# A change to a kernel

A Trainium2 kernel in raw Bass. Each change is traced through the code before it is run; then its result is given, and at the end why.

## The inputs

The reference program's inputs, by name, type and shape:

~~~text
x: float32 [3125, 256]
src: int32 [50000]
dst: int32 [50000]
edge_attr_64: float32 [50000, 64]
L0_gnn_W1: float32 [256, 256]
L0_gnn_b1: float32 [256]
L0_gnn_W2: float32 [256, 256]
L0_gnn_b2: float32 [256]
L0_gnn_W3: float32 [256, 256]
L0_gnn_b3: float32 [256]
L1_gnn_Wv: float32 [256, 256]
L1_gnn_bv: float32 [256]
L1_gnn_wq: float32 [256]
L1_gnn_bq: float32 []
L1_gnn_wk: float32 [256]
L1_gnn_bk: float32 []
L2_gnn_eps: float32 []
L2_gnn_ee_w1: float32 [64, 256]
L2_gnn_ee_b1: float32 [256]
L2_gnn_ee_w2: float32 [256, 256]
L2_gnn_ee_b2: float32 [256]
L2_gnn_w1: float32 [256, 1024]
L2_gnn_b1: float32 [1024]
L2_gnn_g1: float32 [1024]
L2_gnn_be1: float32 [1024]
L2_gnn_w2: float32 [1024, 1024]
L2_gnn_b2: float32 [1024]
L2_gnn_g2: float32 [1024]
L2_gnn_be2: float32 [1024]
L2_gnn_w3: float32 [1024, 256]
L2_gnn_b3: float32 [256]
L2_gnn_bn_g: float32 [256]
L2_gnn_bn_b: float32 [256]
L3_gnn_W1: float32 [256, 256]
L3_gnn_a1_src: float32 [256]
L3_gnn_a1_dst: float32 [256]
L3_gnn_b1: float32 [256]
L3_gnn_W2: float32 [256, 256]
L3_gnn_a2_src: float32 [256]
L3_gnn_a2_dst: float32 [256]
L3_gnn_b2: float32 [256]
~~~

## The kernel

This version passes the check below. Parts that the changes do not touch are left out, as marked.

~~~python
import numpy as np
from contextlib import ExitStack
import concourse.bass as bass
from concourse import mybir
F32 = mybir.dt.float32
F16 = mybir.dt.float16
BF16 = mybir.dt.bfloat16
I32 = mybir.dt.int32
ALU = mybir.AluOpType
ACT = mybir.ActivationFunctionType
AX = mybir.AxisListType
N, D, E, EDIM, HID = 3125, 256, 50000, 64, 1024
P = 125
NB = N // P
NPAIR = E // (2 * P)
PAD = 128
LO = 2048.0
BIG = 1e30
LN_EPS = 1e-5
SLOPE = 0.2
GB = 5
NG = NB // GB
CENTER = 1562
TAKEN = []
class Core:
    pass
def sb_of(nc, ctx):
    return lambda name, shape, dt: ctx.enter_context(nc.sbuf_tensor(name, shape, dt))
def sem_of(nc, ctx):
    def sem(name):
        TAKEN.append(nc.alloc_semaphore(name))
        return TAKEN[-1]
    return sem
def recycle(nc):
    nc.clear_and_free_semaphores(TAKEN)
    TAKEN.clear()
    nc.all_engine_barrier()
def row_bcast(vec, parts, n):
    return bass.AP(vec.tensor, vec.offset, [[0, parts], [1, n]])
def stage_windows(nc, k, dst):
    with ExitStack() as ctx:
        sb, sem = sb_of(nc, ctx), sem_of(nc, ctx)
        H = NPAIR // 2
        pairs_i = sb("pairs_i", [H, 2, 2 * P], I32)
        pairs = sb("pairs", [H, 2, 2 * P], F32)
        ext = sb("ext", [H, 4], F32)
        diag = sb("diag", [H, 4, H], F32)
        ones = sb("ones_w", [H, NB], F32)
        blk_lo = sb("blk_lo", [NB, 1], F32)
        blk_hi = sb("blk_hi", [NB, 1], F32)
        pair_id = sb("pair_id", [NB, 2, H], F32)
        meets = sb("meets", [NB, 2, H], F32)
        cand = sb("cand", [NB, 2, 2, H], F32)
        lohi = sb("lohi", [NB, 2], F32)
        lohi_i = sb("lohi_i", [NB, 2], I32)
        s_in, s_tab, s_diag, s_row, s_win, s_out = (sem(x) for x in (
            "w_in", "w_tables", "w_diag", "w_rows", "w_windows", "w_out"))
        rows = k.ps[0:NB, 0, 0:4 * H].rearrange("p (s h) -> p s h", s=4)
        with nc.Block() as block:
            @block.sync
            def _(sp):
                sp.dma_start(pairs_i[:], dst.rearrange("(p a e) -> p a e", a=2, e=2 * P)).then_inc(s_in, 16)
# ... lines 63 to 69 stand in the diff
                pool.memset(k.src_iota[:], 9999.0)
                pool.drain()
                pool.iota(k.src_iota[:, :, 0:P], pattern=[[P, NB], [1, P]], base=-CENTER, channel_multiplier=0,
                          allow_small_or_imprecise_dtypes=True)
                pool.iota(k.dst_iota[:], pattern=[[1, P]], base=0, channel_multiplier=0,
                          allow_small_or_imprecise_dtypes=True)
                pool.iota(blk_lo[:], pattern=[[0, 1]], base=0, channel_multiplier=P,
                          allow_small_or_imprecise_dtypes=True)
                pool.iota(blk_hi[:], pattern=[[0, 1]], base=P, channel_multiplier=P,
                          allow_small_or_imprecise_dtypes=True)
                pool.iota(pair_id[:], pattern=[[1, 2], [2, H]], base=1, channel_multiplier=0,
                          allow_small_or_imprecise_dtypes=True)
                pool.memset(k.ident[:], 0.0)
                pool.drain()
                pool.affine_select(out=k.ident[:], in_=k.ident[:], compare_op=ALU.not_equal, fill=1.0, base=0,
                                   pattern=[[-1, 128]], channel_multiplier=1)
                pool.drain().then_inc(s_tab, 1)
# ... lines 87 to 92 stand in the diff
                dve.tensor_reduce(ext[:, 0:2], pairs[:], AX.X, ALU.min)
                dve.tensor_reduce(ext[:, 2:4], pairs[:], AX.X, ALU.max)
                dve.wait_ge(s_tab, 1)
                dve.tensor_copy(k.ident16[:], k.ident[0:P, 0:P])
                dve.drain()
                for s in range(4):
                    dve.tensor_scalar(diag[:, s, :], k.ident[0:H, 0:H], ext[:, s:s + 1], None, ALU.mult)
                dve.drain().then_inc(s_diag, 1)
                dve.wait_ge(s_row, 1)
                dve.tensor_scalar(meets[:], rows[:, 2:4, :], blk_lo[:, 0:1], None, ALU.is_ge)
                dve.drain()
                dve.scalar_tensor_tensor(meets[:], rows[:, 0:2, :], blk_hi[:, 0:1], meets[:], ALU.is_lt, ALU.mult)
                dve.drain()
                dve.scalar_tensor_tensor(cand[:, 0], pair_id[:], float(NPAIR + 1), meets[:], ALU.subtract, ALU.mult)
                dve.tensor_tensor(cand[:, 1], pair_id[:], meets[:], ALU.mult)
                dve.drain()
                dve.tensor_reduce(lohi[:, 0:1], cand[:, 0], AX.XY, ALU.min)
                dve.tensor_reduce(lohi[:, 1:2], cand[:, 1], AX.XY, ALU.max)
                dve.drain()
                dve.tensor_scalar(lohi[:, 0:1], lohi[:, 0:1], float(NPAIR), float(NPAIR - 1), ALU.add, ALU.min)
                dve.drain()
                dve.scalar_tensor_tensor(lohi[:, 1:2], lohi[:, 0:1], 1.0, lohi[:, 1:2], ALU.add, ALU.max)
                dve.drain()
                dve.tensor_copy(lohi_i[:], lohi[:])
                dve.drain().then_inc(s_win, 1)
            @block.tensor
            def _(pe):
                pe.wait_ge(s_diag, 1)
                for s in range(4):
                    mm = pe.matmul(rows[:, s, :], ones[:, :], diag[:, s, :], start=(s == 0), stop=True,
                                   skip_group_check=True)
                mm.then_inc(s_row, 1)
def stage_edges(nc, k, srcT, dstT, eaT, ee_w1, ee_b1):
    SCALE = 16.0
    B_HI, B_LO = EDIM, 96
    with ExitStack() as ctx:
        sb, sem = sb_of(nc, ctx), sem_of(nc, ctx)
        ids_i = sb("ids_i", [P, 2, 2 * NPAIR], I32)
        src_f = sb("src_f", [P, 2 * NPAIR], F32)
        dst_f = sb("dst_f", [P, 2 * NPAIR], F32)
        dst_blk = sb("dst_blk", [P, P], F16)
        src_hot = sb("src_hot", [P, 2, NB, PAD], F16)
        dst_hot = sb("dst_hot", [P, 2, P], F16)
        sum_hot = sb("sum_hot", [P, 2, P], F16)
        ea = sb("ea", [128, 2, 2 * P], F32)
        f_hilo = sb("f_hilo", [128, 2, P], F16)
        f_low = sb("f_low", [B_LO + 1, 2, P], F16)
        w_in = sb("w_in_e", [128, 2, D], F32)
        w_hi = sb("w_hi_e", [128, D], F16)
        w_low = sb("w_low_e", [128, D], F16)
        r_hi = sb("r_hi", [P, 2, D + 1], F16)
        r_lo = sb("r_lo", [P, 2, D], F16)
        zero = sb("zero_e", [P, 512], F16)
        a_out = sb("a_out", [128, N], F16)
# ... lines 147 to 154 stand in the diff
        s_seen, s_ready = sem("e_seen"), sem("e_ready")
        mlp = k.ps[0:P, 7, :].rearrange("p (i f) -> p i f", i=2)
# ... lines 157 to 168 stand in the diff
        def dram(t, b):
            return t[b] if isinstance(b, int) else t[bass.ds(b, 1)].rearrange("a p n -> (a p) n")
        with nc.Block() as block:
            @block.sync
            def _(sp):
                sp.dma_start(ids_i[:, 0], srcT).then_inc(s_ids, 16)
                sp.dma_start(ids_i[:, 1], dstT).then_inc(s_ids, 16)
                for half in range(2):
                    sp.dma_start(w_in[half * EDIM:(half + 1) * EDIM, 0, :], ee_w1).then_inc(s_w, 16)
# ... lines 178 to 187 stand in the diff
                        sp.wait_ge(s_fhi, t * 2 + 2)
                        sp.wait_ge(s_ea, t * 16 + 16)
# ... lines 190 to 199 stand in the diff
                    pool.wait_ge(s_store, b * 32 + 32)
                    pool.sem_inc(s_free, 1)
                    pool.wait_ge(s_masks, b + 1)
                    pool.sem_inc(s_seen, 1)
                    pool.dma_start(dram(k.m_dram, b), m_out[:]).then_inc(s_mstore, 16)
                    pool.wait_ge(s_mstore, b * 16 + 16)
                    pool.sem_inc(s_mfree, 1)
            @block.vector
            def _(dve):
                dve.memset(w_in[EDIM:128, 1, :], 0.0)
                dve.drain().then_inc(s_set, 1)
                dve.memset(zero[:], 0.0)
                dve.memset(r_hi[:, :, D:D + 1], 1.0)
                dve.memset(f_low[B_HI:B_LO], 1.0)
                dve.memset(f_low[B_LO:B_LO + 1], 1.0 / LO)
                dve.tensor_scalar(dst_blk[:], k.dst_iota[0:P], float(-CENTER), None, ALU.add)
                dve.wait_ge(s_ids, 32)
                dve.tensor_scalar(src_f[:], ids_i[:, 0], float(-CENTER), None, ALU.add)
                dve.tensor_scalar(dst_f[:], ids_i[:, 1], float(-CENTER), None, ALU.add)
                dve.wait_ge(s_w, 64)
                dve.tensor_copy(w_hi[:], w_in[:, 0, :])
                dve.tensor_scalar(w_in[EDIM:128, 1, :], w_in[EDIM:128, 1, :], SCALE, None, ALU.mult)
                dve.drain()
                dve.tensor_tensor(w_in[0:EDIM, 0, :], w_in[0:EDIM, 0, :], w_hi[0:EDIM], ALU.subtract)
                dve.tensor_copy(w_low[EDIM:128], w_in[EDIM:128, 1, :])
                dve.drain()
                dve.tensor_scalar(w_low[0:EDIM], w_in[0:EDIM, 0, :], LO, None, ALU.mult)
                dve.tensor_tensor(w_in[B_LO:B_LO + 1, 1, :], w_in[B_LO:B_LO + 1, 1, :], w_low[B_LO:B_LO + 1], ALU.subtract)
# ... lines 228 to 247 stand in the diff
                            dve.tensor_scalar(dst_hot[:, i, :], dst_blk[:], dst_f[:, bass.ds(j * 2 + i, 1)], None, ALU.is_equal)
                            dve.tensor_scalar(src_hot[:, i], k.src_iota[0:P], src_f[:, bass.ds(j * 2 + i, 1)], None,
                                              ALU.is_equal).then_inc(s_hot, 1)
                        dve.wait_ge(s_rhi, t + 1)
                        dve.scalar_tensor_tensor(r_lo[:], mlp[:], 0.0, r_hi[:, :, 0:D], ALU.max,
                                                 ALU.subtract).then_inc(s_rlo, 1)
# ... lines 254 to 270 stand in the diff
                masks(NB - 1)
            @block.scalar
# ... lines 273 to 300 stand in the diff
            @block.tensor
# ... lines 302 to 308 stand in the diff
                pe.sem_inc(s_fhi, 4)
                pe.sem_inc(s_free, 1)
                pe.sem_inc(s_mfree, 1)
# ... lines 312 to 333 stand in the diff
                                mm = pe.matmul(chunk(c), src_hot[:, i, c, :], dst_hot[:, i, :], start=False, stop=False,
                                               skip_group_check=True)
                            mm.then_inc(s_used[i], 1)
                        pe.wait_ge(s_rlo, t + 1)
                        pe.wait_ge(s_sumhot, t + 2)
                        for i in range(2):
                            pe.matmul(esum, sum_hot[:, i, :], r_hi[:, i, :], start=False, stop=False,
                                      skip_group_check=True)
# ... lines 342 to 347 stand in the diff
    with eng.Fori(1, NG) as it:
        for i in range(GB):
            step(it * GB + i, i)
    for i in range(tail):
        step(NB + i, i)
def at(s, lag, first=0):
    return not isinstance(s, int) or first <= s - lag < NB
def slot(s, lag, i):
    return (i - lag) % GB
BANK3 = (0, 1, 0, 1, 2)
def split(dve, hi, lo, x2048):
    dve.tensor_scalar(hi, x2048, 1.0 / LO, None, ALU.mult)
    dve.drain()
    return dve.scalar_tensor_tensor(lo, hi, -LO, x2048, ALU.mult, ALU.add)
def stage_first_split(nc, k, x, parts):
    with ExitStack() as ctx:
        sb, sem = sb_of(nc, ctx), sem_of(nc, ctx)
        g = sb("first_g", [P, 2, D], F32)
        s_x, s_deg, s_root = sem("f_x"), sem("f_deg"), sem("f_root")
        with nc.Block() as block:
            @block.sync
            def _(sp):
                sp.dma_start(k.xs[:], x.rearrange("(b p) d -> p b d", p=P)).then_inc(s_x, 16)
            @block.scalar
            def _(act):
                act.wait_ge(s_deg, 1)
                act.activation(k.dinv[:], k.deg1[:], ACT.Sqrt).then_inc(s_root, 1)
            @block.vector
            def _(dve):
                dve.tensor_scalar(k.deg1[:], k.deg[:], 1.0, None, ALU.add).then_inc(s_deg, 1)
                dve.wait_ge(s_root, 1)
                dve.reciprocal(k.dinv[:], k.dinv[:])
                dve.drain()
                dve.tensor_scalar(k.dinv_lo[:], k.dinv[:], LO, None, ALU.mult)
                dve.wait_ge(s_x, 16)
                dve.drain()
                with dve.Fori(0, NB) as b:
                    dve.tensor_scalar(g[:, 0, :], k.xs[:, bass.ds(b, 1), :].rearrange("p a d -> p (a d)"),
                                      k.dinv_lo[:, bass.ds(b, 1)], None, ALU.mult)
                    dve.drain()
                    out = parts[:, bass.ds(b, 1), :].rearrange("p a d -> p (a d)")
                    split(dve, out[:, 0:D], out[:, D:2 * D], g[:, 0, :])
                    dve.drain()
def blk(t, b):
    if isinstance(b, int):
        return t[:, b, :]
    return t[:, bass.ds(b, 1), :].rearrange("p a n -> p (a n)")
def col(t, b):
    return t[:, b:b + 1] if isinstance(b, int) else t[:, bass.ds(b, 1)]
def stage_aggregate(nc, k, name, parts, finish, w, bias, out_parts=None, rb1=None, eps=None):
    gin = finish == "gin"
    with ExitStack() as ctx:
        sb0, sem0 = sb_of(nc, ctx), sem_of(nc, ctx)
        sb = lambda n, s, d: sb0(f"{name}_{n}", s, d)
        sem = lambda n: sem0(f"{name}_{n}")
# ... lines 403 to 410 left out
        s_a = [sem(f"a{i}") for i in range(GB)]
        s_w, s_agg, s_zlo, s_z, s_tr, s_zt, s_y, s_post = (sem(x) for x in (
            "w", "agg", "zlo", "z", "tr", "zt", "y", "post"))
        ps_t = k.ps[:, 6, 0:2 * P].rearrange("p (h n) -> p h n", h=2)
        ps_y = k.ps[0:P, 7, 0:D]
        nw = 2
        if gin:
# ... lines 418 to 421 left out
            s_e = [sem(f"e{i}") for i in range(GB)]
            s_er = sem("er")
            nw = 4
        with nc.Block() as block:
            @block.sync
            def _(sp):
# ... lines 428 to 436 left out
                with sp.Fori(1, NG) as it:
                    for i in range(GB):
                        b = it * GB + i
                        sp.wait_ge(s_agg, it * GB + (i - GB + 1))
                        sp.dma_start(a_ring[:, i, :], k.a_dram[bass.ds(b, 1)].rearrange("a p n -> (a p) n")).then_inc(s_a[i], 16)
                        if gin:
                            sp.wait_ge(s_er, it * GB + (i - GB + 1))
                            sp.dma_start(e_in[:, i, :], k.e_dram[bass.ds(b, 1)].rearrange("a p n -> (a p) n")).then_inc(s_e[i], 16)
            @block.tensor
            def _(pe):
                pe.wait_ge(s_w, 16 * nw)
                def step(s, i, it=None):
                    if at(s, 0):
                        pe.wait_ge(s_a[i], 16 if it is None else it * 16 + 16)
                        bank = BANK3[i]
                        for c in range(NB):
                            pe.matmul(k.ps[0:P, bank, :], a_ring[0:P, i, c * P:(c + 1) * P], parts[:, c, :],
                                      start=(c == 0), stop=False)
                        pe.matmul(k.ps[0:P, bank, :], k.ident16[:], blk(parts, s), start=False,
                                  stop=True).then_inc(s_agg, 1)
                    if at(s, 1):
                        j = slot(s, 1, i)
                        pe.wait_ge(s_z, s)
                        if not isinstance(s, int) or s >= 2:
# ... lines 461 to 465 left out
                    if at(s, 2):
                        j = slot(s, 2, i)
                        pe.wait_ge(s_zt, s - 1)
                        if not isinstance(s, int) or s >= 3:
# ... lines 470 to 481 left out
            def _(act):
                def step(s, i):
                    if at(s, 0):
                        act.wait_ge(s_agg, s + 1)
                        act.mul(z_lo[:, i, :], k.ps[0:P, BANK3[i], D:2 * D], 1.0 / LO).then_inc(s_zlo, 1)
                    if at(s, 1):
                        act.wait_ge(s_tr, s)
                        if not isinstance(s, int) or s >= GB + 1:
                            act.wait_ge(s_y, s - GB)
                        act.copy(zt[:, slot(s, 1, i)], ps_t).then_inc(s_zt, 1)
                in_steps(act, step, 1)
            @block.vector
            def _(dve):
# ... lines 495 to 499 left out
                def step(s, i, it=None):
                    if at(s, 0):
# ... lines 502 to 505 left out
                        dve.tensor_tensor(z[:, i, :], k.ps[0:P, BANK3[i], 0:D], z_lo[:, i, :],
                                          ALU.add).then_inc(s_z, 1)
                    if at(s, 2):
                        b = s - 2
                        dve.wait_ge(s_y, s - 1)
                        if gin:
                            dve.scalar_tensor_tensor(t[:], blk(k.xs, b), eps1[:, 0:1], z[:, slot(s, 2, i), :],
                                                     ALU.mult, ALU.add)
                            dve.scalar_tensor_tensor(g[:], brow[:], col(k.deg1, b), ps_y, ALU.mult,
# ... lines 515 to 519 left out
                        dve.scalar_tensor_tensor(t[:], ps_y, col(k.dinv, b), brow[:], ALU.mult,
                                                 ALU.add).then_inc(s_post, 1)
                        dve.drain()
                        if finish == "gcn":
                            dve.tensor_scalar(g[:], t[:], 0.0, col(k.dinv_lo, b), ALU.max, ALU.mult)
# ... lines 525 to 539 left out
def stage_project(nc, k, name, source, norm, w=None, bias=None, wq=None, wk=None, bq=None, bk=None, parts=None):
    project = w is not None
    with ExitStack() as ctx:
        sb0, sem0 = sb_of(nc, ctx), sem_of(nc, ctx)
        sb = lambda n, s, d: sb0(f"{name}_{n}", s, d)
        sem = lambda n: sem0(f"{name}_{n}")
# ... lines 546 to 553 left out
        s_w, s_x, s_tr, s_xt, s_y, s_h, s_var, s_root = (sem(x) for x in (
            "w", "x", "tr", "xt", "y", "h", "var", "root"))
        ps_t = [k.ps[:, m, 0:2 * P].rearrange("p (h n) -> p h n", h=2) for m in range(3)]
        ps_y = [k.ps[0:P, 3 + m, 0:D] for m in range(3)]
# ... lines 558 to 560 left out
        with nc.Block() as block:
# ... lines 562 to 573 left out
            def _(act):
# ... lines 575 to 579 left out
                def step(s, i):
                    act.wait_ge(s_tr, s + 1)
                    act.copy(xt[:, i], ps_t[BANK3[i]]).then_inc(s_xt, 1)
                in_steps(act, step, 0)
            @block.tensor
            def _(pe):
# ... lines 586 to 588 left out
                def step(s, i):
# ... lines 590 to 595 left out
                    if at(s, 1):
                        j = slot(s, 1, i)
                        pe.wait_ge(s_xt, s)
                        if not isinstance(s, int) or s >= 3:
# ... lines 600 to 605 left out
            def _(dve):
# ... lines 607 to 618 left out
                def step(s, i):
                    if at(s, 0):
                        if norm:
                            dve.tensor_scalar(blk(k.xs, s), blk(k.xs, s), col(k.mean, s), col(k.rstd, s),
                                              ALU.subtract, ALU.mult)
                            dve.drain()
                        if project:
                            if not isinstance(s, int) or s >= GB:
                                dve.wait_ge(s_tr, s - GB + 1)
                            dve.tensor_scalar(xin[:, i, :], blk(source, s), 1.0, None, ALU.mult).then_inc(s_x, 1)
                        if parts is not None:
                            dve.tensor_scalar(g[:], blk(k.xs, s), LO, None, ALU.mult)
# ... lines 631 to 634 left out
                    if project and at(s, 2):
# ... lines 636 to 639 left out
                        if bias is None:
                            dve.tensor_scalar(h, ps_y[BANK3[j]], 1.0, None, ALU.mult).then_inc(s_h, 1)
# ... lines 642 to 644 left out
                        for v in range(2):
                            dve.tensor_tensor(prod[:, v, :], h, wqk[:, v, :], ALU.mult)
# ... lines 647 to 655 left out
                if project:
                    dve.tensor_scalar(k.q_slope[:], k.q[:], SLOPE, None, ALU.mult)
def stage_attention(nc, k, name, finish, bias=None):
# ... lines 659 to 661 left out
    with ExitStack() as ctx:
        sb0, sem0 = sb_of(nc, ctx), sem_of(nc, ctx)
        sb = lambda n, s, d: sb0(f"{name}_{n}", s, d)
        sem = lambda n: sem0(f"{name}_{n}")
# ... lines 666 to 681 left out
        s_cnt = [sem(f"cnt{n}") for n in range(NG)]
        s_mask = [sem(f"mask{n}") for n in range(NG)]
        s_w, s_max, s_qmax, s_tr, s_diag, s_bc, s_r, s_e, s_x, s_p, s_pv, s_out, s_set = (sem(v) for v in (
            "w", "max", "qmax", "tr", "diag", "bc", "r", "e", "x", "p", "pv", "out", "set"))
        def spread(r):
            return (k.ps[0:P, 5 + 2 * r, 0:4 * P].rearrange("p (j n) -> p j n", j=4),
                    k.ps[0:P, 6, r * P:(r + 1) * P])
        def piece(dram, g, n):
            src = dram[g * GB:(g + 1) * GB] if isinstance(g, int) else dram[bass.ds(g * GB, GB)]
# ... lines 691 to 699 left out
        def groups(eng, body):
            body(0, True, False)
            with eng.Fori(1, NG - 1) as g:
                body(g, False, False)
            body(NG - 1, False, True)
        with nc.Block() as block:
# ... lines 706 to 727 left out
            def _(act):
                act.preload_act_table(ACT.Exp)
                def body(g, first, last):
# ... lines 731 to 733 left out
                    for r in range(2):
                        many, one = spread(r)
                        act.copy(rrow[:, r, 0:4, :], many)
                        act.copy(rrow[:, r, 4, :], one)
# ... lines 738 to 748 left out
            def _(dve):
                dve.memset(ones[:], 1.0)
                dve.tensor_scalar(kslope[:], k.kk[:], SLOPE, None, ALU.mult)
# ... lines 752 to 763 left out
                def of_group(tile, g):
                    return tile[:, g * GB:(g + 1) * GB] if isinstance(g, int) else tile[:, bass.ds(g * GB, GB)]
                def limits(g):
# ... lines 767 to 773 left out
                    dve.tensor_scalar(tops[:], top[:], SLOPE, None, ALU.mult)
# ... lines 775 to 777 left out
                    dve.tensor_tensor(rcol[:, 0, :], of_group(k.kk, g), top[:], ALU.subtract)
                    dve.tensor_tensor(rcol[:, 1, :], of_group(kslope, g), top[:], ALU.subtract)
                    dve.drain()
                    for r in range(2):
                        dve.tensor_tensor(diag[:, r], k.ident[0:P, 0:P].unsqueeze(1).to_broadcast([P, GB, P]),
                                          rcol[:, r, :].unsqueeze(2).to_broadcast([P, GB, P]), ALU.mult)
                    dve.drain().then_inc(s_diag, 1)
                def take(g):
                    dve.wait_ge(s_pv, g * NB + NB)
                    dve.tensor_scalar(den[:], k.ps[0:P, 0:GB, D], 1e-30, None, ALU.max)
# ... lines 788 to 790 left out
                    for j in range(GB):
                        other = blk(k.xs, g * GB + j) if finish == "res" else brow[:]
                        dve.scalar_tensor_tensor(t[:, j, :], k.ps[0:P, j, 0:D], den[:, j:j + 1], other, ALU.mult,
                                                 ALU.add).then_inc(s_out, 1)
                def settle(g, j):
# ... lines 796 to 805 left out
                    else:
                        dve.tensor_scalar(blk(k.xs, b), t[:, j, :], 1.0, None, ALU.mult)
                        dve.bn_stats(blk(k.stats, b), t[:, j, :])
                def body(g, first, last):
                    for c in range(NB):
# ... lines 811 to 824 left out
                        dve.scalar_tensor_tensor(p[:, p_slot(c)], x[:], 1.0, chunk(counts, c), ALU.min,
                                                 ALU.mult).then_inc(s_p, 1)
# ... lines 827 to 843 left out
            def _(pe):
                pe.wait_ge(s_set, 1)
                def turn(g):
                    pe.wait_ge(s_qmax, g + 1)
                    if not isinstance(g, int) or g >= 1:
# ... lines 849 to 853 left out
                def rows(g):
                    pe.wait_ge(s_diag, g + 1)
                    for r in range(2):
                        many, one = spread(r)
                        pe.matmul(many, ones[:], diag[:, r, 0:4, :], start=True, stop=True, skip_group_check=True)
                        mm = pe.matmul(one, ones[:], diag[:, r, 4, :], start=True, stop=True, skip_group_check=True)
                    mm.then_inc(s_bc, 1)
                def body(g, first, last):
                    for c in range(NB):
                        pe.wait_ge(s_p, g * NB + (c + 1))
                        for j in range(GB):
                            if c == 0 and not first:
                                pe.wait_ge(s_out, (g - 1) * GB + (j + 1))
                            mm = pe.matmul(k.ps[0:P, j, 0:D + 1], p[:, p_slot(c), j, :], k.h[:, c, :],
# ... lines 868 to 876 left out
def stage_mlp(nc, k, w):
    KH = HID // 128
    with ExitStack() as ctx:
        sb, sem = sb_of(nc, ctx), sem_of(nc, ctx)
# ... lines 881 to 896 left out
        s_w, s_in, s_tr0, s_ht = sem("m_w"), sem("m_in"), sem("m_tr0"), sem("m_ht")
        s_mm = [sem("m_mm1"), sem("m_mm2"), sem("m_mm3")]
        s_var = [sem("m_var1"), sem("m_var2"), sem("m_var3")]
        s_root = [sem("m_root1"), sem("m_root2"), sem("m_root3")]
        s_scale = [sem("m_scale1"), sem("m_scale2")]
        s_un = [sem("m_un1"), sem("m_un2")]
        s_tr = [sem("m_tr1"), sem("m_tr2")]
        s_ut = [sem("m_ut1"), sem("m_ut2")]
        s_read = [sem("m_read1"), sem("m_read2"), sem("m_read3")]
        ps_h = k.ps[:, 0, 0:2 * P].rearrange("p (h n) -> p h n", h=2)
        ps_m = [k.ps[0:P, 1:3, :], k.ps[0:P, 3:5, :]]
        ps_3 = k.ps[0:P, 7, 0:D]
        ps_u = k.ps[:, 5:7, 0:4 * P].rearrange("p m (c n) -> p m c n", c=4)
        with nc.Block() as block:
            @block.sync
            def _(sp):
# ... lines 913 to 915 left out
                for n, v in enumerate(("b1", "b2")):
                    sp.dma_start(rows[:, n, :], row_bcast(w[v], P, HID)).then_inc(s_w, 16)
                for n, v in enumerate(("b3", "bn_g", "bn_b")):
                    sp.dma_start(rows3[:, n, :], row_bcast(w[v], P, D)).then_inc(s_w, 16)
                for n, v in enumerate(("g1", "be1", "g2", "be2")):
                    with nc.allow_non_contiguous_dma(reason="4 vectors of 1024"):
                        sp.dma_start(cols[:, n, :], w[v].rearrange("(c p) -> p c", p=128)).then_inc(s_w, 16)
            def blocks(eng, before, part):
                before()
                part(0, True, False)
                with eng.Fori(1, NB - 1) as b:
# ... lines 927 to 929 left out
            def _(pe):
# ... lines 931 to 968 left out
                def part(b, begin, end):
                    if not isinstance(b, int) or b >= 2:
# ... lines 971 to 977 left out
                    if not begin:
                        pe.wait_ge(s_ut[0], b * KH + KH)
                        turn(1, b - 1)
                        if not isinstance(b, int) or b >= 2:
# ... lines 982 to 989 left out
            def _(act):
                act.preload_act_table(ACT.Sqrt)
                act.wait_ge(s_w, 16 * 12)
                def head(b):
                    act.wait_ge(s_tr0, b + 1)
                    act.copy(ht[:], ps_h).then_inc(s_ht, 1)
# ... lines 996 to 998 left out
                def hidden(l, b):
                    root(l, b)
                    act.wait_ge(s_scale[l], b + 1)
                    act.activation(un[:, l, :], u[:, l, :], ACT.Identity, bias=rs[:, l, 1:2],
                                   scale=rs[:, l, 0:1]).then_inc(s_un[l], 1)
                def turned(l, b):
                    for c in range(KH):
                        if c % 4 == 0:
                            act.wait_ge(s_tr[l], b * 2 + (c // 4 + 1))
                        act.activation(ut[:, l, c, :], ps_u[:, c // 4, c % 4, :], ACT.Relu,
                                       bias=cols[:, 2 * l + 1, c:c + 1],
                                       scale=cols[:, 2 * l, c:c + 1]).then_inc(s_ut[l], 1)
# ... lines 1011 to 1013 left out
                def part(b, begin, end):
# ... lines 1015 to 1019 left out
                    if not begin:
                        if not isinstance(b, int) or b >= 2:
# ... lines 1022 to 1033 left out
            def _(dve):
# ... lines 1035 to 1042 left out
                def hidden(l, b, begin=False):
# ... lines 1044 to 1053 left out
                    dve.scalar_tensor_tensor(rs[:, l, 1:2], mv[:, l, 0:1], -1.0, rs[:, l, 0:1], ALU.mult,
                                             ALU.mult).then_inc(s_scale[l], 1)
                def bring(b, begin=False):
                    if not begin:
                        dve.wait_ge(s_tr0, b)
                    dve.tensor_scalar(hin[:], blk(k.y, b), 1.0, None, ALU.mult).then_inc(s_in, 1)
                def out(b):
# ... lines 1061 to 1068 left out
                    dve.tensor_scalar(r3[:], r3[:], mv[:, 2, 0:1], rs[:, 2, 0:1], ALU.subtract, ALU.mult)
                    dve.drain()
                    dve.tensor_tensor(r3[:], r3[:], rows3[:, 1, :], ALU.mult)
                    dve.drain()
                    dve.tensor_tensor(r3[:], r3[:], rows3[:, 2, :], ALU.add)
                    dve.drain()
                    dve.scalar_tensor_tensor(blk(k.xs, b), r3[:], 0.0, blk(k.xs, b), ALU.max, ALU.add)
                    dve.drain()
                    dve.bn_stats(blk(k.stats, b), blk(k.xs, b))
                    dve.drain()
                def before():
                    bring(0, begin=True)
                    hidden(0, 0, begin=True)
                def part(b, begin, end):
                    if not end:
                        bring(b + 1)
                        hidden(0, b + 1)
                    if not begin:
                        out(b - 1)
                    hidden(1, b, begin)
                blocks(dve, before, part)
                out(NB - 1)
def stage_add_loops(nc, k):
    with ExitStack() as ctx:
        sb, sem = sb_of(nc, ctx), sem_of(nc, ctx)
        diag = sb("loops", [P, NB, P], F16)
        open_ = sb("loops_open", [P, NB, P], BF16)
        s_in, s_add, s_out = sem("l_in"), sem("l_add"), sem("l_out")
        with nc.Block() as block:
            @block.sync
            def _(sp):
                for b in range(NB):
                    sp.dma_start(diag[:, b, :], k.a_dram[b, 0:P, b * P:(b + 1) * P]).then_inc(s_in, 16)
                    sp.dma_start(open_[:, b, :], k.m_dram[b, 0:P, b * P:(b + 1) * P]).then_inc(s_in, 16)
                sp.wait_ge(s_add, 1)
                for b in range(NB):
                    sp.dma_start(k.a_dram[b, 0:P, b * P:(b + 1) * P], diag[:, b, :]).then_inc(s_out, 16)
                    sp.dma_start(k.m_dram[b, 0:P, b * P:(b + 1) * P], open_[:, b, :]).then_inc(s_out, 16)
                sp.wait_ge(s_out, 32 * NB)
            @block.vector
            def _(dve):
                dve.wait_ge(s_in, 32 * NB)
                each = k.ident16[:].unsqueeze(1).to_broadcast([P, NB, P])
                dve.tensor_tensor(diag[:], diag[:], each, ALU.add)
                dve.scalar_tensor_tensor(open_[:], each, 0.0, open_[:], ALU.is_equal, ALU.mult)
                dve.drain().then_inc(s_add, 1)
def stage_last(nc, k, out):
    with ExitStack() as ctx:
        sem = sem_of(nc, ctx)
        s_norm, s_store = sem("o_norm"), sem("o_store")
        with nc.Block() as block:
            @block.sync
            def _(sp):
                sp.dma_start(out.rearrange("(b p) d -> p b d", p=P), k.xs[:]).then_inc(s_store, 16)
                sp.wait_ge(s_store, 16)
def program(nc, ins, outs, upto=99):
    TAKEN.clear()
    with ExitStack() as ctx:
        sb = sb_of(nc, ctx)
        k = Core()
# ... lines 1129 to 1135 stand in the diff
        k.mv = sb("mv", [P, NB, 2], F32)
        k.windows_dram = nc.dram_tensor("windows_dram", (NB, 2), I32).ap()
        k.a_dram = nc.dram_tensor("a_dram", (NB, 128, N), F16).ap()
        k.m_dram = nc.dram_tensor("m_dram", (NB, 128, N), BF16).ap()
        k.e_dram = nc.dram_tensor("e_dram", (NB, P, D), F32).ap()
        with ExitStack() as early:
            sbe = sb_of(nc, early)
            k.src_iota = sbe("src_iota", [128, NB, PAD], F16)
            k.dst_iota = sbe("dst_iota", [128, P], F32)
            stage_windows(nc, k, ins["dst"])
            stage_edges(nc, k, ins["srcT"], ins["dstT"], ins["eaT"], ins["L2_gnn_ee_w1"], ins["L2_gnn_ee_b1"])
        k.xs = sb("xs", [P, NB, D], F32)
        def finish():
            stage_last(nc, k, outs["out"])
        with ExitStack() as gcn:
            sbg = sb_of(nc, gcn)
            pa, pb = sbg("parts_a", [P, NB, 2 * D], F16), sbg("parts_b", [P, NB, 2 * D], F16)
            stage_first_split(nc, k, ins["x"], pa)
            stage_aggregate(nc, k, "g1", pa, "gcn", ins["W1T"], ins["L0_gnn_b1"], out_parts=pb)
            stage_aggregate(nc, k, "g2", pb, "gcn", ins["W2T"], ins["L0_gnn_b2"], out_parts=pa)
            stage_aggregate(nc, k, "g3", pa, "last", ins["W3T"], ins["L0_gnn_b3"])
        if upto == 1:
            return finish()
        with ExitStack() as att:
            k.h = sb_of(nc, att)("h_att", [P, NB, D + 1], F32)
            stage_project(nc, k, "p1", k.xs, True, ins["L1_gnn_Wv"], ins["L1_gnn_bv"], ins["L1_gnn_wq"],
                          ins["L1_gnn_wk"], ins["L1_gnn_bq"], ins["L1_gnn_bk"])
            stage_attention(nc, k, "t1", "res")
        if upto == 2:
            return finish()
        k.y = sb("y", [P, NB, D], F32)
        with ExitStack() as gin:
            pa = sb_of(nc, gin)("parts_c", [P, NB, 2 * D], F16)
            stage_project(nc, k, "p2", k.xs, True, parts=pa)
            stage_aggregate(nc, k, "gi", pa, "gin", ins["L2_gnn_ee_w2"], ins["L2_gnn_ee_b2"],
                            rb1=ins["L2_gnn_ee_b1"], eps=ins["L2_gnn_eps"])
        stage_mlp(nc, k, {v: ins["L2_gnn_" + v] for v in ("w1", "w2", "w3", "b1", "b2", "b3", "g1", "be1", "g2", "be2", "bn_g", "bn_b")})
        if upto == 3:
            return finish()
        recycle(nc)
        stage_add_loops(nc, k)
        k.h = sb("h_att2", [P, NB, D + 1], F32)
        stage_project(nc, k, "p3", k.xs, True, ins["L3_gnn_W1"], None, ins["L3_gnn_a1_src"], ins["L3_gnn_a1_dst"])
        stage_attention(nc, k, "t3", "relu", ins["L3_gnn_b1"])
        stage_project(nc, k, "p4", k.y, False, ins["L3_gnn_W2"], None, ins["L3_gnn_a2_src"], ins["L3_gnn_a2_dst"])
        stage_attention(nc, k, "t4", "both", ins["L3_gnn_b2"])
        stage_project(nc, k, "p5", k.xs, True)
        finish()
_AS_THEY_ARE = ("x", "dst", "L0_gnn_b1", "L0_gnn_b2", "L0_gnn_b3", "L1_gnn_Wv", "L1_gnn_bv", "L1_gnn_wq", "L1_gnn_bq",
                "L1_gnn_wk", "L1_gnn_bk", "L2_gnn_eps", "L2_gnn_ee_w1", "L2_gnn_ee_b1", "L2_gnn_ee_w2", "L2_gnn_ee_b2",
                "L2_gnn_w1", "L2_gnn_b1", "L2_gnn_g1", "L2_gnn_be1", "L2_gnn_w2", "L2_gnn_b2", "L2_gnn_g2",
                "L2_gnn_be2", "L2_gnn_w3", "L2_gnn_b3", "L2_gnn_bn_g", "L2_gnn_bn_b", "L3_gnn_W1", "L3_gnn_a1_src",
                "L3_gnn_a1_dst", "L3_gnn_b1", "L3_gnn_W2", "L3_gnn_a2_src", "L3_gnn_a2_dst", "L3_gnn_b2")
def kernel(**inputs):
    import concourse.bacc as bacc
# ... lines 1191 to 1194 left out
    a["eaT"] = np.concatenate([inputs["edge_attr_64"].T] * 2)
# ... lines 1196 to 1204 left out
~~~

## The check

Each version is built for the chip and then run in the instruction-level simulator with its race detector on. The run must end, and the outputs must be finite and agree with the reference within bounds. A version can fail by a data race, a semaphore race, a deadlock, NaN or inf, wrong values, a read of memory that it has not written, or a refusal by the build. The simulator fills memory that was never written with NaN and refuses most reads of bytes that still belong to an earlier tile.

## Change 1, to the kernel above

~~~diff
--- before.py
+++ after.py
@@ -63,7 +63,7 @@
                 sp.wait_ge(s_win, 1)
                 sp.dma_start(k.windows_dram, lohi_i[:]).then_inc(s_out, 16)
                 sp.wait_ge(s_out, 16)
-                sp.dma_start(k.windows[:], k.windows_dram.rearrange("b s -> (b s)")[None, :]).then_inc(s_out, 16)
+                sp.dma_start(k.windows[:, 0:2 * NB], k.windows_dram.rearrange("b s -> (b s)")[None, :]).then_inc(s_out, 16)
                 sp.wait_ge(s_out, 32)
             @block.gpsimd
             def _(pool):
@@ -87,6 +87,7 @@
             @block.vector
             def _(dve):
                 dve.memset(ones[:], 1.0)
+                dve.memset(k.windows[:, 2 * NB:], 0)
                 dve.wait_ge(s_in, 16)
                 dve.tensor_copy(pairs[:], pairs_i[:])
                 dve.drain()
@@ -147,8 +148,8 @@
         m_out = sb("m_out", [128, N], BF16)
         e_out = sb("e_out", [P, D], F32)
         s_ids, s_w, s_set, s_store, s_mstore = (sem(x) for x in ("e_ids", "e_w", "e_set", "e_store", "e_mstore"))
-        s_ea, s_fhi, s_flo, s_mlp, s_rhi, s_rlo, s_hot, s_acc, s_evac, s_free, s_masks, s_mfree = (sem(x) for x in (
-            "e_ea", "e_fhi", "e_flo", "e_mlp", "e_rhi", "e_rlo", "e_hot", "e_acc", "e_evac", "e_free", "e_masks",
+        s_ea, s_fhi, s_flo, s_mlp, s_rhi, s_rlo, s_hot, s_acc, s_out_a, s_out_v, s_free, s_masks, s_mfree = (sem(x) for x in (
+            "e_ea", "e_fhi", "e_flo", "e_mlp", "e_rhi", "e_rlo", "e_hot", "e_acc", "e_out_a", "e_out_v", "e_free", "e_masks",
             "e_mfree"))
         s_used = [sem("e_used0"), sem("e_used1")]
         s_sumhot = sem("e_sumhot")
@@ -157,12 +158,18 @@
         esum = k.ps[0:P, 6, 128:128 + D + 1]
         def chunk(c):
             return k.ps[:, c // 4, (c % 4) * P:(c % 4 + 1) * P]
-        def window(eng, b):
-            at2 = b * 2
-            lo_at = k.windows[0:1, at2:at2 + 1] if isinstance(b, int) else k.windows[0:1, bass.ds(at2, 1)]
-            hi_at = k.windows[0:1, at2 + 1:at2 + 2] if isinstance(b, int) else k.windows[0:1, bass.ds(at2 + 1, 1)]
-            lo = eng.value_load(lo_at, min_val=0, max_val=NPAIR - 1)
-            hi = eng.value_load(hi_at, min_val=1, max_val=NPAIR)
+        def next_window(eng, regs, b):
+            for n, reg in enumerate(regs):
+                eng.reg_load(reg, k.windows[0:1, 2 * b + n:2 * b + n + 1] if isinstance(b, int)
+                             else k.windows[0:1, bass.ds(b * 2 + n, 1)])
+        def window_regs(eng, name):
+            regs = [eng.alloc_register(f"{name}_window_{n}") for n in ("lo", "hi")]
+            next_window(eng, regs, 0)
+            return regs
+        def window(eng, regs, b):
+            lo = eng.snap(regs[0], min_val=0, max_val=NPAIR - 1)
+            hi = eng.snap(regs[1], min_val=1, max_val=NPAIR)
+            next_window(eng, regs, b + 1)
             return lo, hi
         def slot_of(tile, t):
             return tile[:, bass.ds(t % 2, 1)].rearrange("p a (i e) -> p (a i) e", i=2)
@@ -178,10 +185,11 @@
                 sp.wait_ge(s_set, 1)
                 for row in (B_HI, B_LO):
                     sp.dma_start(w_in[row:row + 1, 1, :], ee_b1[None, :]).then_inc(s_w, 16)
+                regs = window_regs(sp, "sp")
                 done = sp.alloc_register("sp_pairs")
                 sp.reg_mov(done, 0)
                 with sp.Fori(0, NB) as b:
-                    lo, hi = window(sp, b)
+                    lo, hi = window(sp, regs, b)
                     with sp.Fori(lo, hi) as j:
                         t = sp.snap(done)
                         sp.wait_ge(s_flo, t + 1)
@@ -190,10 +198,18 @@
                         sp.dma_start(ea[:, bass.ds(t % 2, 1)].rearrange("p a e -> p (a e)"),
                                      eaT[:, bass.ds(j * (2 * P), 2 * P)]).then_inc(s_ea, 16)
                         sp.reg_add(done, done, 1)
+                t = sp.snap(done)
+                sp.wait_ge(s_flo, t + 1)
+                sp.wait_ge(s_fhi, t * 2 + 2)
+                sp.wait_ge(s_ea, t * 16 + 16)
+                sp.dma_start(ea[:, bass.ds(t % 2, 1)].rearrange("p a e -> p (a e)"), eaT[:, 0:2 * P]).then_inc(s_ea, 16)
+                sp.wait_ge(s_ea, t * 16 + 32)
+                sp.sem_inc(s_seen, 1)
             @block.gpsimd
             def _(pool):
                 with pool.Fori(0, NB) as b:
-                    pool.wait_ge(s_evac, b * 2 + 4)
+                    pool.wait_ge(s_out_a, b * 2 + 4)
+                    pool.wait_ge(s_out_v, b * 2 + 4)
                     pool.sem_inc(s_seen, 1)
                     pool.dma_start(dram(k.a_dram, b), a_out[:]).then_inc(s_store, 16)
                     pool.dma_start(dram(k.e_dram, b), e_out[:]).then_inc(s_store, 16)
@@ -228,20 +244,23 @@
                 dve.drain()
                 dve.tensor_scalar(w_low[B_LO:B_LO + 1], w_in[B_LO:B_LO + 1, 1, :], LO, None, ALU.mult)
                 dve.drain().then_inc(s_set, 1)
+                regs = window_regs(dve, "dve")
                 done = dve.alloc_register("dve_pairs")
                 dve.reg_mov(done, 0)
+                def low_features(t):
+                    dve.wait_ge(s_fhi, t * 2 + 6)
+                    dve.scalar_tensor_tensor(f_hilo[EDIM:128], slot_of(ea[EDIM:128], t), SCALE, f_hilo[EDIM:128], ALU.mult,
+                                             ALU.subtract).then_inc(s_flo, 1)
                 def masks(b):
-                    dve.wait_ge(s_evac, b * 2 + 4)
+                    dve.wait_ge(s_out_a, b * 2 + 4)
+                    dve.wait_ge(s_out_v, b * 2 + 4)
                     dve.wait_ge(s_mfree, b + 1)
                     dve.tensor_scalar(m_out[:], a_out[:], 0.0, -BIG, ALU.is_equal, ALU.mult)
                     dve.drain().then_inc(s_masks, 1)
                 def body(b, first=False):
-                    lo, hi = window(dve, b)
+                    lo, hi = window(dve, regs, b)
                     with dve.Fori(lo, hi) as j:
                         t = dve.snap(done)
-                        dve.wait_ge(s_fhi, t * 2 + 6)
-                        dve.scalar_tensor_tensor(f_hilo[EDIM:128], slot_of(ea[EDIM:128], t), SCALE, f_hilo[EDIM:128], ALU.mult,
-                                                 ALU.subtract).then_inc(s_flo, 1)
                         for i in range(2):
                             dve.wait_ge(s_used[i], t + 1)
                             dve.wait_ge(s_sumhot, t + 1)
@@ -254,17 +273,20 @@
                         dve.wait_ge(s_hot, t * 2 + 2)
                         dve.tensor_scalar(sum_hot[:], dst_hot[:], 1.0, None, ALU.mult).then_inc(s_sumhot, 1)
                         dve.reg_add(done, done, 1)
+                        low_features(dve.snap(done))
                     dve.tensor_scalar(dst_blk[:], dst_blk[:], float(P), None, ALU.add)
+                    dve.drain()
                     if not first:
                         masks(b - 1)
                     dve.wait_ge(s_free, b + 1)
                     t = dve.snap(done)
                     dve.wait_ge(s_acc, t * 2 + 2)
-                    dve.tensor_copy(a_out[:, 16 * P:24 * P].rearrange("p (k n) -> p k n", k=2), k.ps[:, 4:6, 0:4 * P])
+                    dve.tensor_copy(a_out[:, 16 * P:24 * P].rearrange("p (k n) -> p k n", k=2),
+                                    k.ps[:, 4:6, 0:4 * P]).then_inc(s_out_v, 1)
                     dve.tensor_copy(a_out[:, 24 * P:], chunk(24))
                     dve.tensor_copy(col(k.deg, b), esum[:, D:D + 1])
-                    dve.tensor_scalar(e_out[:], esum[:, 0:D], 1.0 / SCALE, None, ALU.mult)
-                    dve.drain().then_inc(s_evac, 1)
+                    dve.tensor_scalar(e_out[:], esum[:, 0:D], 1.0 / SCALE, None, ALU.mult).then_inc(s_out_v, 1)
+                low_features(dve.snap(done))
                 body(0, first=True)
                 with dve.Fori(1, NB) as b:
                     body(b)
@@ -273,28 +295,33 @@
             def _(act):
                 act.preload_act_table(ACT.Relu)
                 act.wait_ge(s_set, 2)
+                regs = window_regs(act, "act")
                 done = act.alloc_register("act_pairs")
                 act.reg_mov(done, 0)
+                def high_features(t):
+                    act.wait_ge(s_mlp, t * 2 + 2)
+                    act.wait_ge(s_ea, t * 16 + 32)
+                    act.sem_inc(s_ready, 1)
+                    act.activation(f_hilo[:], slot_of(ea, t), ACT.Copy, scale=SCALE).then_inc(s_fhi, 1)
+                    act.activation(f_low[0:EDIM], slot_of(ea[0:EDIM], t), ACT.Copy, scale=SCALE / LO).then_inc(s_fhi, 1)
                 def body(b, first=False):
-                    lo, hi = window(act, b)
+                    lo, hi = window(act, regs, b)
                     with act.Fori(lo, hi) as j:
                         t = act.snap(done)
-                        act.wait_ge(s_mlp, t * 2 + 2)
-                        act.wait_ge(s_ea, t * 16 + 32)
-                        act.sem_inc(s_ready, 1)
-                        act.activation(f_hilo[:], slot_of(ea, t), ACT.Copy, scale=SCALE).then_inc(s_fhi, 1)
-                        act.activation(f_low[0:EDIM], slot_of(ea[0:EDIM], t), ACT.Copy, scale=SCALE / LO).then_inc(s_fhi, 1)
                         act.wait_ge(s_acc, t * 2 + 2)
                         act.wait_ge(s_mlp, t * 2 + 4)
                         act.activation(r_hi[:, :, 0:D], mlp[:], ACT.Relu).then_inc(s_rhi, 1)
                         act.reg_add(done, done, 1)
+                        high_features(act.snap(done))
                     if not first:
                         act.wait_ge(s_masks, b)
                     act.wait_ge(s_free, b + 1)
                     t = act.snap(done)
                     act.wait_ge(s_acc, t * 2 + 2)
-                    act.copy(a_out[:, 0:16 * P].rearrange("p (k n) -> p k n", k=4), k.ps[:, 0:4, 0:4 * P])
-                    act.drain().then_inc(s_evac, 1)
+                    for m in range(2):
+                        act.copy(a_out[:, 8 * m * P:8 * (m + 1) * P].rearrange("p (k n) -> p k n", k=2),
+                                 k.ps[:, 2 * m:2 * m + 2, 0:4 * P]).then_inc(s_out_a, 1)
+                high_features(act.snap(done))
                 body(0, first=True)
                 with act.Fori(1, NB) as b:
                     body(b)
@@ -302,7 +329,8 @@
             def _(pe):
                 pe.sem_inc(s_mlp, 2)
                 pe.sem_inc(s_acc, 2)
-                pe.sem_inc(s_evac, 2)
+                pe.sem_inc(s_out_a, 2)
+                pe.sem_inc(s_out_v, 2)
                 pe.sem_inc(s_flo, 2)
                 pe.sem_inc(s_ea, 16)
                 pe.sem_inc(s_sumhot, 1)
@@ -312,22 +340,28 @@
                 pe.sem_inc(s_used[0], 1)
                 pe.sem_inc(s_used[1], 1)
                 pe.wait_ge(s_set, 2)
+                regs = window_regs(pe, "pe")
                 done = pe.alloc_register("pe_pairs")
                 pe.reg_mov(done, 0)
+                def edge_mlp(t):
+                    pe.wait_ge(s_flo, t + 3)
+                    for i in range(2):
+                        pe.matmul(mlp[:, i], f_hilo[:, i, :], w_hi[:], start=True, stop=False,
+                                  skip_group_check=True)
+                        pe.matmul(mlp[:, i], f_low[:, i, :], w_low[0:B_LO + 1], start=False, stop=True,
+                                  skip_group_check=True).then_inc(s_mlp, 1)
+                edge_mlp(pe.snap(done))
                 with pe.Fori(0, NB) as b:
-                    lo, hi = window(pe, b)
-                    pe.wait_ge(s_evac, b * 2 + 2)
+                    lo, hi = window(pe, regs, b)
                     for bank in range(7):
+                        if bank == 0 or bank == 2:
+                            pe.wait_ge(s_out_a, b * 2 + (1 + bank // 2))
+                        if bank == 4 or bank == 6:
+                            pe.wait_ge(s_out_v, b * 2 + (bank // 2 - 1))
                         pe.matmul(k.ps[:, bank, :], zero[:, 0:128], zero[:], start=True, stop=True,
                                   skip_group_check=True)
                     with pe.Fori(lo, hi) as j:
                         t = pe.snap(done)
-                        pe.wait_ge(s_flo, t + 3)
-                        for i in range(2):
-                            pe.matmul(mlp[:, i], f_hilo[:, i, :], w_hi[:], start=True, stop=False,
-                                      skip_group_check=True)
-                            pe.matmul(mlp[:, i], f_low[:, i, :], w_low[0:B_LO + 1], start=False, stop=True,
-                                      skip_group_check=True).then_inc(s_mlp, 1)
                         for i in range(2):
                             pe.wait_ge(s_hot, t * 2 + (i + 1))
                             for c in range(NB):
@@ -342,6 +376,7 @@
                             pe.matmul(esum[:, 0:D], sum_hot[:, i, :], r_lo[:, i, :], start=False, stop=False,
                                       skip_group_check=True).then_inc(s_acc, 1)
                         pe.reg_add(done, done, 1)
+                        edge_mlp(pe.snap(done))
 def in_steps(eng, step, tail):
     for i in range(GB):
         step(i, i)
@@ -1129,7 +1164,7 @@
         k.ps = ctx.enter_context(nc.psum_tensor("ps", [128, 8, 512], F32))
         k.ident = sb("ident", [128, 128], F32)
         k.ident16 = sb("ident16", [P, P], F16)
-        k.windows = sb("windows", [1, 2 * NB], I32)
+        k.windows = sb("windows", [1, 2 * (NB + 1)], I32)
         k.deg, k.deg1, k.dinv, k.dinv_lo, k.rstd, k.mean, k.q, k.kk, k.q_slope = (sb(v, [P, NB], F32) for v in (
             "deg", "deg1", "dinv", "dinv_lo", "rstd", "mean", "q", "kk", "q_slope"))
         k.stats = sb("stats", [P, NB, 6], F32)
~~~

### Trace

1. The hunks in order:
 - 63: the windows DMA targets `k.windows[:, 0:2 * NB]`.
 - 87: DVE memset of `k.windows[:, 2 * NB:]`.
 - 147: `s_evac` becomes `s_out_a` and `s_out_v`.
 - 157: `value_load` becomes `reg_load` into two kept registers, one window ahead.
 - 178/190: SP uses the registers, then makes one extra `ea` load after its loop.
 - Pool and masks: waits on both new semaphores.
 - DVE: `low_features` moves to the end of a trip; a drain follows the `dst_blk` update; the evacuation incs move onto instructions.
 - ACT: `high_features` moves likewise; the copy is split in two.
 - PE: `edge_mlp` moves one pair ahead; bank clearing waits per pair of banks.
 - 1129: `windows` grows to 52 words.

2. Windows bytes. DMA shape is [1,50] into columns 0..49, and the memset covers 50..51 in int32. The largest index is at b=24: `bass.ds(b * 2 + n, 1)` with b+1=25 gives 50 and 51, inside 52. Who writes them before the read? The memset stands ahead of `dve.drain().then_inc(s_win, 1)`, SP waits `s_win`, and the reads are in the next Block. The zero pair loaded at b=24 is never snapped, so `min_val=1` on hi is not violated.

3. Registers. Does `next_window(eng, regs, b + 1)` corrupt lo and hi already handed to `Fori(lo, hi)`? `snap` turns a register into a value that survives a rewrite of that register; the two snaps precede the loads. Trip b=0 snaps window 0 and loads 1; the dynamic loop at b=1 snaps 1 and loads 2; b=24 snaps 24. DVE and ACT enter through `body(0)` with the integer path loading window 1. `done` is snapped again after each `reg_add`, so `t` is current. Closed on the documented meaning of snap.

4. Edge-feature pipeline, start. PE gives `s_mlp` 2, `s_flo` 2, `s_ea` 16, `s_fhi` 4. SP load 0 needs flo 1, fhi 2, ea 16: met; ea becomes 32. ACT `high_features(0)` needs mlp 2 and ea 32: met; fhi becomes 6. DVE `low_features(0)` needs fhi 6; flo becomes 3. PE `edge_mlp(0)` needs flo 3; mlp becomes 4. No circular wait.

5. Middle trip t. ACT waits acc 2t+2 (pair t-1 summed) and mlp 2t+4 (`edge_mlp(t)`), writes `r_hi`, then `high_features(t+1)` needs mlp 2(t+1)+2 = 2t+4 and ea 16t+48. The SP load t+1 needs flo t+2 and fhi 2t+4, that is low and high of t-1; both are behind. DVE takes `s_rhi` t+1, writes `r_lo`, then `sum_hot`, then low(t+1) at fhi 2t+8. PE finishes hot and esum matmuls of t, then waits flo t+4. All of these are reached.

6. Overwrites in that pipeline. Does `edge_mlp(t+1)` overwrite bank 7 while it is read? PE has already passed `pe.wait_ge(s_rlo, t + 1)`; DVE's `r_lo` followed `s_rhi`, so ACT and DVE have both finished reading. Does ACT overwrite `f_hilo` under PE? mlp 2t+4 means both halves of `edge_mlp(t)` completed, and those followed low(t). Does load t+2 overwrite `ea` slot t%2? It needs flo t+3 (low(t)) and fhi 2t+6 (high(t)). `r_lo` and `sum_hot` are rewritten only after `s_rhi`, behind acc 2t+2. Every overwrite is ordered.

7. Last trip, T pairs in total. ACT `high_features(T)` needs ea 16T+32. SP's tail issues load T after flo T+1, fhi 2T+2, ea 16T+16, all reached by pair T-2 and load T-1. The extra load fills the whole slot from `eaT[:, 0:2 * P]`, so no NaN arises. low(T) and `edge_mlp(T)` then run; nothing reads the resulting `mlp`. SP waits for its load. Incrementing `s_seen` from SP as well as Pool is harmless in the printed lines, as no wait on it appears.

8. The final `edge_mlp(T)` has no later waiter in its Block, while `f_hilo` and `w_hi` are then freed and a later tensor may land there. Does Block exit hold the next writer? Elsewhere, the last DVE line of `stage_project` writes `k.q_slope` with neither drain nor inc, and a later Block uses project outputs, so Block exit serves as the completion boundary. The Trainium skill does not say how a Block ends; this is a remaining, small risk.

9. Evacuation counts. Start 2 each. ACT in body b-1 brings `s_out_a` to 2b+1 after banks 0,1 and to 2b+2 after banks 2,3. PE at b waits 2b+1 before bank 0 (`1 + bank // 2`) and 2b+2 before bank 2. DVE brings `s_out_v` to 2b+1 after banks 4,5 and to 2b+2 on `e_out`, the last of three reads of bank 6. PE waits at bank 4 for 2b+1 (`4 // 2 - 1` = 1) and at bank 6 for 2b+2. At b=0 the values 1 and 2 are met by PE's own incs; at b=24 they are 49 and 50. PE clears 0,1 while ACT reads 2,3: different banks, which the Trainium skill's page on PSUM permits. The incs sit on the reading instructions, which that page says fire on completion.

10. Does the `e_out` inc cover the `a_out[:, 24 * P:]` and `deg` copies ahead of it? The Trainium skill's PSUM page calls the VectorE queue strict FIFO, though on its VectorE page the pipeline flush is not a visibility fence for an unsynchronised read. Here readers wait on the later instruction's completion. `masks(b)` and Pool wait 2b+4 on both counters: 2+2(b+1), exact.

11. Lost end-of-body drain. Next trip reads `dst_blk`; the new `dve.drain()` follows its update. `a_out` is reread by DVE only through `masks`, which waits `s_out_v`. `a_out` rewriting still waits `s_free` b+1, and ACT also waits `s_masks` b. Nothing else depended on it.

12. Semaphore sources. Initial PE incs precede the other engines': ACT's first `s_out_a` inc and DVE's first `s_out_v` inc follow an `s_acc` wait fed by PE work; DVE's first `s_flo` inc waits fhi 6, which includes PE's 4, issued after PE's flo inc. Loads are serialised by ea 16t+16, so no two DMAs share a count.

13. Operands. low's inputs both start at partition 64; the split ACT copy is [128,2,512] fp32 PSUM to F16 SBUF, 1024 columns each, in place of 2048. Legal.

14. No fault stands. The riskiest access is PE clearing banks while others still evacuate, closed by the step 9 counts. The residual doubts are snap semantics and the unwaited tail matmul. The expectation is a pass.

Verdict before the run: it passes the check (chance of passing: 83 in 100).

### Result

The version passed the check.

## Why change 1 passed

A near version failed with a data race:

~~~text
RaceCondition: Single-core race (core 0)
READ(dst_blk) without proper synchronization with prior op WRITE(dst_blk) which is DVE instruction #323, but this READ is only synchronized with DVE instructions through #321.
Prior Instruction I-388 : DVE TensorScalarPtr out=[dt.float16@dst_blk_set:[[125, 125], [1, 125]]] in=[dt.float16@dst_blk_set:[[125, 125], [1, 125]], 125] op0=AluOpType.add reverse0=False op1=AluOpType.bypass reverse1=False apply_transpose=False is_tensor_scalar_addr=False is_scalar_tensor_tensor=False is_tensor_tensor_scan=False negate_second_output=False 
[cut]
~~~

From that version to this one:

~~~diff
--- before.py
+++ after.py
@@ -205,4 +205,5 @@
                 sp.dma_start(ea[:, bass.ds(t % 2, 1)].rearrange("p a e -> p (a e)"), eaT[:, 0:2 * P]).then_inc(s_ea, 16)
                 sp.wait_ge(s_ea, t * 16 + 32)
+                sp.sem_inc(s_seen, 1)
             @block.gpsimd
             def _(pool):
@@ -275,4 +276,5 @@
                         low_features(dve.snap(done))
                     dve.tensor_scalar(dst_blk[:], dst_blk[:], float(P), None, ALU.add)
+                    dve.drain()
                     if not first:
                         masks(b - 1)
~~~

The weakest place is the end of the DVE `body`. The passing kernel closed each block with `dve.drain().then_inc(s_evac, 1)`. Besides signalling, that drain stood between the in-place write `dve.tensor_scalar(dst_blk[:], dst_blk[:], float(P), None, ALU.add)` and the next block's read of `dst_blk[:]` for `dst_hot`. The change removes it and puts the increments on the copies themselves, so another line has to complete the write. That is the `dve.drain()` placed straight after the update.

The near version lacks that drain. Its message names a read of `dst_blk` synchronized with DVE only through #321, while the write is #323, a TensorScalarPtr add in place on [125,125] float16. That is the update by `P`. The reading instruction is cut off; it is likely the `dst_hot` compare of the following block.

The rule comes from the message and from the Trainium skill's VectorE page: queue order and the pipeline flush do not make a same-engine read after write safe.

The two versions also differ by `sp.sem_inc(s_seen, 1)`. The message does not concern it, and no wait on `s_seen` is printed. The evacuation counts hold as well: waits 2b+1 and 2b+2 follow exactly the copies of the banks that PE then clears.

On a chip. No chip run of this version is shown, and a pass in the simulator leaves that open.

The trace in hindsight. The forecast was right. Step 11 decided it: it names the lost end-of-body drain, the next trip's read of `dst_blk`, and the new `dve.drain()`. Step 14 nevertheless ranked PE's bank clearing as the riskiest access, while the near run broke on `dst_blk`.

One statement is false. Step 13 gives the split ACT copy as "[128,2,512]" with "1024 columns each, in place of 2048"; the slice is `0:4 * P` with P = 125, so it is [128,2,500], with 1000 columns each in place of 2000. The copy is legal all the same. Step 11's "Nothing else depended on it" is loose: the same drain also carried the `s_evac` increment that `masks`, Pool and PE waited for, now replaced by `s_out_v`, which steps 9 and 10 had counted. Step 8's "neither drain nor inc" concerns `k.q_slope`, whose surroundings are partly left out, so its Block-exit inference was a guess. The pass settles, for the simulator, the doubts over snap and the unwaited tail matmul.

To carry over. When an end-of-loop drain is replaced by increments on individual instructions, list every same-engine write it also completed for the next trip, such as an in-place update, and find the line that now completes each.
